# A change to a kernel

A Trainium2 kernel in raw Bass. Each change is traced through the code before it is run; then its result is given, and at the end why.

## The inputs

From the reference program:

~~~python
kernel_name = 'mk_vit_tower_d1_tok_img768_r4_baa32f'
~~~

The reference program's inputs, by name, type and shape:

~~~text
x: float32 [128, 3, 64, 64]
L0_tok_W: float32 [192, 768]
L0_tok_b: float32 [192]
L0_attn_W_attn: float32 [192, 576]
L0_attn_b_attn: float32 [576]
L0_attn_W_proj: float32 [192, 192]
L0_attn_b_proj: float32 [192]
L0_ffn_norm_scale: float32 [192]
L0_ffn_gate_w: float32 [16, 192]
L0_ffn_gate_b: float32 [16]
L0_ffn_mlp1_w: float32 [16, 768, 192]
L0_ffn_mlp1_b: float32 [16, 768]
L0_ffn_mlp2_w: float32 [16, 192, 384]
L0_ffn_mlp2_b: float32 [16, 192]
~~~

## The kernel

This version passes the check below. Parts that the changes do not touch are left out, as marked.

~~~python
import math
from contextlib import ExitStack
import numpy as np
import concourse.bass as bass
from concourse import mybir
ALU = mybir.AluOpType
ACT = mybir.ActivationFunctionType
AX_X = mybir.AxisListType.X
F32 = mybir.dt.float32
BF16 = mybir.dt.bfloat16
I32 = mybir.dt.int32
U32 = mybir.dt.uint32
P = 128
TOKENS = 2048
TILES = TOKENS // P
SEQ = 16
IMGS = P // SEQ
DIM = 192
HALF = DIM // 2
PATCH = 768
PCH = PATCH // P
HEADS, HD = 12, 16
HH = HEADS // 2
EXPERTS, TOPK = 16, 4
INNER = 384
ICH = INNER // P
# ... lines 27 to 33 left out
ROW = 212
W_AT, ID_AT = DIM, DIM + EXPERTS
EARLY, EARLY_TILES = 4, 10
FINAL = SLOTS - EARLY
TABLE_STEPS, EARLY_STEPS, EARLY_SOON = 29, 18, 8
GROUP = 32
PAIRS = P // GROUP
YCH = HEADS // (P // GROUP)
V_N = DIM + HD
STAGES = 7
PACKETS = 4
# ... lines 45 to 47 left out
EARLY_PAIRS = EARLY // 2
R_PAIRS = (SLOTS + 1) // 2
REST, LIN = INNER, 2 * INNER
LOADS_E = 7
# ... lines 52 to 96 left out
def build(nc, x, consts, w_tok, b_tok, w_qkv, b_qkv, w_proj, nscale, w_gate, b_gate,
          w1, b1, w2, b2, out):
    routed = nc.dram_tensor("routed_rows", (SPARE + P, ROW), F32, kind="Internal").ap()
    with ExitStack() as ctx:
        def sb(name, shape, dt=F32):
            return ctx.enter_context(nc.sbuf_tensor(name, shape, dt))
# ... lines 103 to 106 left out
        banks = [bank(f"bank{i}") for i in range(8)]
# ... lines 108 to 111 left out
        ident = const("ident")
# ... lines 113 to 119 left out
        b1_sb = sb("b1_sb", [2 * ICH * EXPERTS, P])
# ... lines 121 to 135 left out
        qk = sb("qk", [P, 2 * DIM])
        qT = sb("qT", [HALF, 2, P])
        k_spread_all = sb("k_spread", [P, 2, IMGS, HH * SEQ])
        k_spread = k_spread_all[0:HALF].rearrange("p c i (h k) -> p c (i h k)", h=HH).rearrange(
# ... lines 140 to 146 left out
        yT = sb("yT", [P, YCH, P])
# ... lines 148 to 151 left out
        packet = [sb(f"packet{i}", [P, ROW]) for i in range(PACKETS)]
        tT = sb("tT", [HALF + 1, 2, P])
        top_v, top_i = sb("top_v", [P, 8]), sb("top_i", [P, 8], U32)
        top_d, top_e, top_w = sb("top_d", [P, TOPK]), sb("top_e", [P, TOPK]), sb("top_w", [P, TOPK])
        esum, einv = sb("esum", [P, 1]), sb("einv", [P, 1])
        onehot = sb("onehot", [P, TOPK, EXPERTS])
        onehot_w = sb("onehot_w", [P, TOPK, EXPERTS])
        onehot_r = sb("onehot_r", [P, TOPK, EXPERTS])
        combT = sb("combT", [EXPERTS, P])
# ... lines 161 to 167 stand in the diff
        passed = sb("passed", [P, EXPERTS])
        of_tile = sb("of_tile", [P, 11])
        ends_at = sb("ends_at", [P, EXPERTS])
# ... lines 171 to 174 left out
        pad_to = sb("pad_to", [P, SLOTS], I32)
        table_i = sb("table_i", [1, 4, SLOTS], I32)
        ones_f = sb("ones_f", [P, EXPERTS])
        full_i, full_i2 = sb("full_i", [P, EXPERTS], I32), sb("full_i2", [P, EXPERTS], I32)
        full, fend, fjump = sb("full", [P, EXPERTS]), sb("fend", [P, EXPERTS]), sb("fjump", [P, EXPERTS])
        fpassed, fends_at, fjumped = (sb(n, [P, EXPERTS]) for n in ("fpassed", "fends_at", "fjumped"))
        of_early = sb("of_early", [P, 8])
# ... lines 182 to 188 left out
        rows += [a[:, 0:ROW] for a in (rope_c, rope_s, qk)]
# ... lines 190 to 193 left out
        row_to = sb("row_to", [P, NY], I32)
        gate_act = [k_spread_all[:, b].rearrange("p i a -> p (i a)")[:, 0:INNER] for b in range(2)]
        lin = [v_sb[:, b, 0:INNER] for b in range(2)]
        act_sb = [p_spread[:, ICH * b:ICH * (b + 1), :] for b in range(4)]
# ... lines 198 to 200 left out
        ps_e, ps_b = banks[0][:, 0:DIM], banks[0][:, 256:256 + DIM]
        ps_qk = banks[1][:, 0:2 * DIM]
        def turned(b, a, rows=HALF):
            return banks[b][0:rows, a:a + 2 * P].rearrange("p (c t) -> p c t", c=2)
        ps_yT = banks[2][:, 0:YCH * P].rearrange("p (c t) -> p c t", c=YCH)
        ps_r, ps_cnt = banks[2][:, 384:384 + EXPERTS], banks[2][:, 416:416 + EXPERTS]
        ps_qT, ps_g = turned(3, 0), banks[3][:, 256:256 + EXPERTS]
        ps_kT = turned(4, 0)
        ps_v, ps_p = banks[5][:, 0:DIM], banks[5][:, 256:256 + DIM]
# ... lines 210 to 216 stand in the diff
        ps_rT, ps_rT_early = [turned(4, 0, P), turned(5, 0, P)], [turned(4, 0, P), turned(4, 256, P)]
        ps_yo = [banks[6][:, 0:DIM], banks[7][:, 0:DIM]]
        consts_in, wtok_in, wqkv_in, wsmall_in = sem("consts_in"), sem("wtok_in"), sem("wqkv_in"), sem("wsmall_in")
        x_in = [sem("x_in0"), sem("x_in1")]
        experts_in, base_out, dump_out = sem("experts_in"), sem("base_out"), sem("dump_out")
        b1_turned = sem("b1_turned")
        setup_pool, setup_dve, setup_act = sem("setup_pool"), sem("setup_dve"), sem("setup_act")
        names = ("embedded h0_ready stats1_ready mv1_ready ve1_ready rstd1_ready xn_ready xn_turned xnT_ready "
                 "qk_done v_done rope_c_ready rope_s_ready qk_ready v_ready q_turned k_turned qT_ready k_spread_ready scores_done "
                 "half_s_ready sc1_ready rmax_ready sc2_ready prob_ready rsum_ready rinv_done rinv_ready p_pair_ready pT_ready "
                 "p_spread_ready pv_done yT_ready proj_done h1_ready stats2_ready mv2_ready "
                 "ve2_ready roots_ready base_ready gain_ready shift_ready normed_ready t_row_ready t_turned "
                 "tT_ready gated top_v_ready top_i_ready top_d_ready top_e_ready einv_ready top_w_ready "
                 "onehot_ready onehot_w_ready comb_ready token_ready chosen_ready ranked comb_turned "
                 "combT_ready b2_done base_full place_ready onehot_r_ready row_i_ready "
                 "chosen_before_ready").split()
        s = {n: sem(n) for n in names}
        scattered = [sem(f"scattered{i}") for i in range(PACKETS)]
        early_counted, early_step, early_turned, early_ready = (
            sem(n) for n in ("early_counted", "early_step", "early_turned", "early_ready"))
# ... lines 237 to 243 left out
        def wait(eng, semaphore, count):
            if not (isinstance(count, int) and count <= 0):
                eng.wait_ge(semaphore, count)
        def rows_out(t, buf):
            return (t - buf) * 16 * TOPK // PACKETS
# ... lines 249 to 251 left out
            for n in range(tiles + stages - 1):
                step(lambda k: n - k if 0 <= n - k < tiles else None,
                     lambda k, back=0: min(max(n - back - k + 1, 0), tiles), n)
# ... lines 255 to 261 stand in the diff
            def written_out(n):
                step(lambda k: n - k if 0 <= n - k < tiles else None,
                     lambda k, back=0: min(max(n - back - k + 1, 0), tiles), n)
            for n in range(begin, first):
                written_out(n)
            with eng.Fori(first, last - unroll + 1, unroll) as n0:
                for u in range(unroll):
                    step(lambda k: n0 + (u - k), lambda k, back=0: n0 + (u - k + 1 - back), u)
            for n in range(last, tiles + stages - 1):
# ... lines 271 to 275 left out
        def slots_of(pair, n):
            if pair is None:
# ... lines 278 to 282 left out
        def _(sp):
# ... lines 284 to 287 left out
            sp.dma_start(wqkv_sb[0:HALF], w_qkv).then_inc(wqkv_in, 16)
            sp.dma_start(wqkv_sb[HALF:HALF + 1, 1, :], b_qkv).then_inc(wqkv_in, 16)
            sp.dma_start(wproj_sb[:], w_proj).then_inc(wsmall_in, 16)
            sp.dma_start(nscale_bc[:], nscale.to_broadcast([P, DIM])).then_inc(wsmall_in, 16)
            sp.dma_start(wgate_sb[0:HALF], w_gate).then_inc(wsmall_in, 16)
            sp.dma_start(wgate_sb[HALF:HALF + 1, 1, :], b_gate).then_inc(wsmall_in, 16)
            sp.dma_start(b2_sb[:], b2).then_inc(wsmall_in, 16)
            sp.dma_start(b1_sb[:], b1[0].rearrange("e (c p) -> (e c) p", p=P)).then_inc(wsmall_in, 16)
# ... lines 296 to 299 left out
            def load_expert(e):
                one = bass.ds(e, 1)
                half, third = P // 2, P - HALF
                for to, col, c, at, rows_n, a, n in (
# ... lines 304 to 306 left out
                    sp.dma_start(w1_sb[to:to + rows_n, one, col:col + n], w1[at:at + rows_n, c, one, a:a + n]
                                 ).then_inc(experts_in, 16)
                sp.dma_start(w2_sb[:, bass.ds(e, 1)], w2[:, bass.ds(e, 1)]).then_inc(experts_in, 16)
            def store_base(t):
                wait(sp, s["base_full"], t + 1)
# ... lines 312 to 335 left out
            sp.wait_ge(early_ready, 1)
            sp.wait_ge(s["embedded"], TILES)
            for buf in range(PACKETS):
                sp.wait_ge(scattered[buf], 16 * TOPK * ((EARLY_TILES + PACKETS - 1 - buf) // PACKETS))
# ... lines 340 to 346 left out
            for buf in range(PACKETS):
                sp.wait_ge(scattered[buf], 16 * TOPK * TILES // PACKETS)
# ... lines 349 to 360 left out
        def _(pe):
            mm, turn = nc.tensor.matmul, nc.tensor.transpose
            def bank_free(*owed):
                for name, count in owed:
                    wait(pe, s[name], count)
            def embed(t, buf, loads):
                pe.wait_ge(x_in[buf], loads)
                for c in range(PCH):
                    last = mm(ps_e, x_sb[buf][:, c, :], wtok_sb[:, c, :], start=(c == 0), stop=(c == PCH - 1))
                last.then_inc(s["embedded"], 1)
            def turn_halves(t, dst, src, ready, done):
                pe.wait_ge(s[ready], t + 1)
                for c in range(2):
                    last = turn(dst[:, c, :], src[:, c * HALF:(c + 1) * HALF], ident)
                last.then_inc(s[done], 1)
            def rank(t):
                pe.wait_ge(s["chosen_ready"], t + 1)
                pe.wait_ge(s["chosen_before_ready"], t + 1)
                to = ranks_of(t)
                mm(to, before_bf[:], chosen[:], start=True, stop=False)
                mm(to, ones_bf[:], chosen_before[:], start=False, stop=True).then_inc(s["ranked"], 1)
                if t == EARLY_TILES:
# ... lines 383 to 389 stand in the diff
                mm(ps_qk, xnT[:, 1, :], wqkv_sb[:, 1, 0:2 * DIM], start=False, stop=True).then_inc(s["qk_done"], 1)
            def v_product(t):
                mm(ps_v, xnT[0:HALF, 0, :], wqkv_sb[0:HALF, 0, 2 * DIM:], start=True, stop=False)
                mm(ps_v, xnT[:, 1, :], wqkv_sb[:, 1, 2 * DIM:], start=False, stop=True).then_inc(s["v_done"], 1)
            def scores(t):
                pe.wait_ge(s["qT_ready"], t + 1)
                pe.wait_ge(s["k_spread_ready"], t + 1)
                n = HH * GROUP
                for c in range(2):
                    for j in range(PAIRS):
                        a = j * GROUP
                        last = mm(ps_s[a:a + GROUP, c * n:(c + 1) * n], qT[:, c, a:a + GROUP],
                                  k_spread[:, c, j].rearrange("p h i k -> p (h i k)"), start=True, stop=True)
                last.then_inc(s["scores_done"], 1)
            def project(t):
                pe.wait_ge(s["yT_ready"], t + 1)
                for c in range(YCH):
                    last = mm(ps_p, yT[:, c, :], wproj_sb[:, c, :], start=(c == 0), stop=(c == YCH - 1))
                last.then_inc(s["proj_done"], 1)
            def gate(t):
                pe.wait_ge(s["tT_ready"], t + 1)
                mm(ps_g, tT[0:HALF, 0, :], wgate_sb[0:HALF, 0, :], start=True, stop=False)
                mm(ps_g, tT[:, 1, :], wgate_sb[:, 1, :], start=False, stop=True).then_inc(s["gated"], 1)
            def experts_bias(t):
                pe.wait_ge(s["combT_ready"], t + 1)
                mm(bias_of(t), combT[:], b2_sb[:], start=True, stop=True).then_inc(s["b2_done"], 1)
            def values(t, buf):
                pe.wait_ge(s["p_spread_ready"], t + 1)
                for h in range(HEADS):
                    g, c = h % (P // GROUP), h // (P // GROUP)
                    last = mm(ps_yT[g * GROUP:(g + 1) * GROUP, c, :], v_sb[:, buf, h * HD:(h + 2) * HD],
                              p_spread[:, h, :], start=True, stop=True)
                last.then_inc(s["pv_done"], 1)
            def turn_rows(j, buf, count):
                pe.wait_ge(rows_in[buf], count)
                wait(pe, r["rT_ready"], j - 1)
                for c in range(2):
                    a = c * (DIM - P)
                    last = turn(ps_rT[buf % 2][:, c, :], rows[buf][:, a:a + P], ident)
                last.then_inc(r["rows_turned"], 1)
            def first_whole(j, buf, start):
# ... lines 431 to 435 left out
                for part, dst in enumerate((ps_glu[buf % 2], ps_lin[buf % 2])):
                    for c in range(ICH):
                        a = part * LIN + c * P
                        last = mm(dst[:, c * P:(c + 1) * P], w[:, a:a + P], t[:, part, :],
                                  start=(start and c == 0), stop=(not start and c == ICH - 1))
                return last
            def first_rest(j, buf, start):
# ... lines 443 to 448 left out
                for c in range(ICH):
                    for part, dst in enumerate(parts):
                        k = half * (1 - part)
                        last = mm(dst[:, c * P:(c + 1) * P], w[k:k + half, REST + c * P:REST + (c + 1) * P],
# ... lines 453 to 463 left out
            def second_layer(j, buf, expert):
                pe.wait_ge(r["act_ready"], j + 1)
                wait(pe, r["y_out_ready"], j - 1)
                for c in range(ICH):
                    last = mm(ps_yo[buf % 2], act_sb[buf % 4][:, c, :],
                              w2_sb[:, bass.ds(expert, 1), c, :].rearrange("p a f -> p (a f)"),
                              start=(c == 0), stop=(c == ICH - 1))
                last.then_inc(r["experts_done"], 1)
            def expert_of(j):
                return pe.value_load(table_i[0:1, 0, bass.ds(j, 1)], min_val=0, max_val=EXPERTS - 1)
            def turn_early(pair):
                for j in (2 * pair, 2 * pair + 1):
                    pe.wait_ge(rows_in[j], 16)
                    wait(pe, r["rT_ready"], 2 * pair)
                    for c in range(2):
                        a = c * (DIM - P)
                        last = turn(ps_rT_early[j % 2][:, c, :], rows[j][:, a:a + P], ident)
                    last.then_inc(r["rows_turned"], 1)
            def second_early(pair):
                experts = [expert_of(j) for j in (2 * pair, 2 * pair + 1)]
                for j, expert in zip((2 * pair, 2 * pair + 1), experts):
                    if j == 1:
                        pe.wait_ge(table_ready, 1)
# ... lines 487 to 493 stand in the diff
                    turn_halves(tile(1), ps_xT, xn, "xn_ready", "xn_turned")
                if tile(2) is not None:
                    bank_free(("qT_ready", seen(2, 1)), ("top_i_ready", seen(5, 1)))
                    turn_halves(tile(2), ps_qT, qk[:, 0:DIM], "qk_ready", "q_turned")
                    bank_free(("k_spread_ready", seen(2, 1)))
                    turn_halves(tile(2), ps_kT, qk[:, DIM:2 * DIM], "qk_ready", "k_turned")
# ... lines 500 to 506 stand in the diff
                    qk_product(tile(1))
                if tile(6) is not None:
                    bank_free(("place_ready", seen(6, 1)), ("yT_ready", seen(3, 1)))
                    if tile(6) >= TILES - 2:
                        bank_free(("h1_ready", TILES))
                    rank(tile(6))
                    if tile(6) == TILES - 1:
                        mm(ps_cnt_late, ones_bf[:], chosen[:], start=True, stop=False)
# ... lines 515 to 532 stand in the diff
                    embed(t, par, 16 * (t // 2 + 1) if isinstance(t, int) else (t - par) * 8 + 16)
                if isinstance(tile(0), int) and tile(0) == 0:
                    pe.wait_ge(consts_in, 16)
                    pe.wait_ge(wqkv_in, 32)
# ... lines 537 to 539 left out
                    pe.wait_ge(setup_dve, 3)
                if tile(5) is not None:
                    bank_free(("top_i_ready", seen(5, 1)), ("qT_ready", seen(2)))
                    gate(tile(5))
                if tile(2) is not None:
                    bank_free(("sc1_ready", seen(2, 1)), ("combT_ready", seen(6)))
                    scores(tile(2))
                if tile(6) is not None:
                    bank_free(("base_full", seen(6, 1)), ("h0_ready", seen(0)))
                    if tile(6) >= TILES - 3:
                        bank_free(("tT_ready", seen(5)))
                    if tile(6) == TILES - 1:
                        first_end(0, 0)
                        bank_free(("top_i_ready", TILES))
                        first_layer(1, 1, False)
                    experts_bias(tile(6))
                if tile(1) is not None:
                    bank_free(("v_ready", seen(1, 1)), ("h1_ready", seen(4)))
# ... lines 558 to 571 stand in the diff
            unrolled(STAGES, TILES, step)
            turn_early(1)
            first_layer(2, 2, True)
            pe.wait_ge(s["combT_ready"], TILES)
            pe.wait_ge(table_step, TABLE_STEPS)
            for i, a in enumerate((0, 1, 2, 10)):
                mm(ps_tab[:, i * FINAL:(i + 1) * FINAL], of_tile[0:FINAL, a:a + 1], ident[0:FINAL, 0:FINAL],
                   start=True, stop=True)
            mm(ps_valid, of_tile[0:FINAL, 3:4].to_broadcast([FINAL, P]), ident[0:FINAL, 0:FINAL],
               start=True, stop=True).then_inc(table_turned, 1)
            first_layer(3, 3, False)
            pe.wait_ge(s["base_full"], TILES)
# ... lines 584 to 586 left out
            for j in (EARLY, EARLY + 1):
                turn_rows(j, j, 16)
            def r_step(pair, seen, n):
                for i, (j, buf) in enumerate(slots_of(pair(1), n - 1)):
                    first_layer(j, buf, i == 0)
                if isinstance(pair(2), int) and pair(2) < EARLY_PAIRS:
                    experts = []
                else:
                    experts = [expert_of(j) for j, buf in slots_of(pair(2), n - 2)]
# ... lines 596 to 601 left out
        def _(act):
            def copy(dst, src):
                return nc.scalar.activation(dst, src, ACT.Copy)
            for tile_T in (xnT, tT):
                act.wait_ge(setup_pool, 1)
                copy(tile_T[HALF:HALF + 1, 1, :], ones_bf[HALF:HALF + 1, :]).then_inc(setup_act, 1)
            def move(t, dst, src, done, free, ready):
                act.wait_ge(s[done], t + 1)
                wait(act, s[free], t)
                copy(dst, src).then_inc(s[ready], 1)
            def spread_keys(t):
                act.wait_ge(s["k_turned"], t + 1)
                wait(act, s["scores_done"], t)
                for h in range(HH):
                    last = nc.scalar.activation(
                        k_spread[:, :, :, h], ps_kT.rearrange("p c (j i k) -> p c j i k", j=PAIRS, i=2),
                        ACT.Copy, scale=const("head", HALF)[:, h:h + 1])
                last.then_inc(s["k_spread_ready"], 1)
            def spread_probs(t):
                act.wait_ge(s["pT_ready"], t + 1)
                wait(act, s["pv_done"], t)
                for j in range(PAIRS):
                    a = j * GROUP
                    last = copy(p_spread[a:a + GROUP, :, a:a + GROUP], pT[a:a + GROUP])
                last.then_inc(s["p_spread_ready"], 1)
            def gate(j, buf):
                b = buf % 2
                act.wait_ge(r["first_done"], j + 1)
                wait(act, r["act_ready"], j - 1)
                for c in range(ICH):
                    a = c * P
                    last = nc.scalar.activation(gate_act[b][:, a:a + P], ps_glu[b][:, a:a + P], ACT.Silu,
                                                bias=w1_now[b][:, GLU_B + c:GLU_B + c + 1], scale=ALPHA)
                last.then_inc(r["gate_ready"], 1)
            def copy_w1(j, buf, expert):
                wait(act, r["first_done"], j - 1)
                wait(act, r["gate_ready"], j - 1)
                wait(act, r["lin_ready"], j - 1)
                copy(w1_now[buf % 2][:], w1_sb[:, bass.ds(expert, 1), :].rearrange("p a f -> p (a f)")
                     ).then_inc(r["w1_ready"], 1)
# ... lines 642 to 644 left out
            def note_weight(j, buf, expert):
                wait(act, r["y_out_ready"], j - NX + 1)
                nc.scalar.activation(row_w[:, buf:buf + 1], rows[buf][:, bass.ds(expert + W_AT, 1)], ACT.Copy,
                                     scale=1.0 / ALPHA).then_inc(r["noted"], 1)
            def experts_early(pair):
                return [act.value_load(table_i[0:1, 0, bass.ds(j, 1)], min_val=0, max_val=EXPERTS - 1)
                        for j in (2 * pair, 2 * pair + 1)]
            def turned_early(pair):
                for j in (2 * pair, 2 * pair + 1):
                    act.wait_ge(r["rows_turned"], 2 * pair + 2)
                    copy(rT[j % 2][:], ps_rT_early[j % 2]).then_inc(r["rT_ready"], 1)
            def step(tile, seen, n):
                if tile(3) is not None:
# ... lines 658 to 662 left out
                if tile(1) is not None:
                    move(tile(1), xnT[0:HALF], ps_xT, "xn_turned", "v_done", "xnT_ready")
                if tile(2) is not None:
                    move(tile(2), qT[:], ps_qT, "q_turned", "scores_done", "qT_ready")
                    t = tile(2)
# ... lines 668 to 692 stand in the diff
                    act.wait_ge(s["gain_ready"], t + 1)
                    wait(act, s["t_row_ready"], t)
                    nc.scalar.activation(normed[:], h1[:], ACT.Identity, bias=shift[:, 0:1], scale=roots[:, 0:1]
                                         ).then_inc(s["normed_ready"], 1)
                    nc.scalar.activation(h0[:, t, :], h1[:], ACT.Identity, bias=shift[:, 1:2], scale=gain[:]
                                         ).then_inc(s["base_ready"], 1)
                if tile(5) is not None:
                    t = tile(5)
# ... lines 701 to 708 stand in the diff
            copy_w1(2, 2, experts[2])
            turned_early(1)
            gate(1, 1)
            copy_w1(3, 3, experts[3])
            for j in range(EARLY):
                note_weight(j, j, experts[j])
            gate(2, 2)
            gate(3, 3)
            act.wait_ge(table_ready, 1)
            new = [(j, j) for j in (EARLY, EARLY + 1)]
            experts = experts_early(EARLY_PAIRS)
            for at, e in zip(new, experts):
                copy_w1(*at, e)
            for at in new:
                turned_rows(*at)
            for at, e in zip(new, experts):
                note_weight(*at, e)
            def r_step(pair, seen, n):
                new, old = slots_of(pair(0), n), slots_of(pair(1), n - 1)
                experts = [act.value_load(table_i[0:1, 0, bass.ds(j, 1)], min_val=0, max_val=EXPERTS - 1)
                           for j, buf in new]
                for at in old[0:1]:
                    gate(*at)
                for at, e in list(zip(new, experts))[0:1 if old else 2]:
# ... lines 733 to 744 left out
        def _(dve):
# ... lines 746 to 748 left out
            V.tensor_copy(before_bf[:], const("before")).then_inc(setup_dve, 1)
            V.tensor_copy(head_i[:], const("heads"))
            V.tensor_copy(token_i[:], const("token")).then_inc(setup_dve, 1)
# ... lines 752 to 754 left out
            V.tensor_scalar(nscale_bc[:], nscale_bc[:], T_SCALE, None, ALU.mult).then_inc(setup_dve, 1)
            dve.wait_ge(setup_dve, 3)
# ... lines 757 to 760 left out
            def embed_add(t):
                dve.wait_ge(s["embedded"], t + 1)
                V.tensor_tensor(h0_of(t), ps_e, btok_bc[:], ALU.add).then_inc(s["h0_ready"], 1)
            def embed_stats(t):
                dve.wait_ge(s["h0_ready"], t + 1)
# ... lines 766 to 776 left out
            def rope_products(t):
# ... lines 778 to 785 left out
                V.tensor_tensor(rope_s[:].rearrange("p (h f u) -> p h f u", h=2 * HEADS, u=2),
                                view[:, :, :, ::-1], sin, ALU.mult).then_inc(s["rope_s_ready"], 1)
            def rope_add(t):
                dve.wait_ge(s["rope_s_ready"], t + 1)
                wait(dve, s["k_turned"], t)
                V.tensor_tensor(qk[:], rope_c[:], rope_s[:], ALU.add).then_inc(s["qk_ready"], 1)
# ... lines 792 to 797 left out
            def score_second(t):
                of_pair = ps_s.rearrange("p (h i k) -> p h i k", h=HEADS, i=2)
                dve.wait_ge(s["half_s_ready"], t + 1)
                V.scalar_tensor_tensor(sc1[:], of_pair[:, :, 1], const("own")[:, 1:2], half_s[:], ALU.mult, ALU.add
                                       ).then_inc(s["sc1_ready"], 1)
            def score_max(t):
                dve.wait_ge(s["sc1_ready"], t + 1)
# ... lines 805 to 832 left out
            def attn_add(t):
                dve.wait_ge(s["proj_done"], t + 1)
                wait(dve, s["base_ready"], t)
                wait(dve, s["normed_ready"], t)
                V.tensor_tensor(h1[:], ps_p, h0_of(t), ALU.add).then_inc(s["h1_ready"], 1)
            def attn_stats(t):
                dve.wait_ge(s["h1_ready"], t + 1)
                alone(dve)
                V.bn_stats(stats2[:], h1[:]).then_inc(s["stats2_ready"], 1)
            def attn_aggr(t):
# ... lines 843 to 845 left out
            def norm2(t):
                dve.wait_ge(s["normed_ready"], t + 1)
                wait(dve, scattered[t % PACKETS], rows_out(t, t % PACKETS))
                V.tensor_tensor(packet[t % PACKETS][:, 0:DIM], normed[:], nscale_bc[:], ALU.mult
                                ).then_inc(s["t_row_ready"], 1)
            def top_max(t):
                dve.wait_ge(s["gated"], t + 1)
                alone(dve)
                V.max(top_v[:], ps_g).then_inc(s["top_v_ready"], 1)
            def top_index(t):
                dve.wait_ge(s["top_v_ready"], t + 1)
                alone(dve)
                V.max_index(top_i[:], top_v[:], ps_g).then_inc(s["top_i_ready"], 1)
# ... lines 859 to 861 left out
            def mark_experts(t):
                dve.wait_ge(s["top_i_ready"], t + 1)
# ... lines 864 to 881 left out
            def combine(t):
                dve.wait_ge(s["onehot_w_ready"], t + 1)
                V.tensor_reduce(packet[t % PACKETS][:, W_AT:W_AT + EXPERTS], onehot_w[:].rearrange("p k e -> p e k"), AX_X, ALU.add
                                ).then_inc(s["comb_ready"], 1)
            def note_token(t):
                V.tensor_copy(packet[t % PACKETS][:, ID_AT:ID_AT + 1].bitcast(I32), token_i[:, t:t + 1]
                              ).then_inc(s["token_ready"], 1)
            def place_all(t):
# ... lines 890 to 892 left out
                V.tensor_tensor(place[:], ranks_of(t), const("region"), ALU.add).then_inc(s["place_ready"], 1)
                V.tensor_tensor(chosen_before[:], chosen_before[:], chosen[:], ALU.add
                                ).then_inc(s["chosen_before_ready"], 1)
            def place_chosen(t):
                dve.wait_ge(s["place_ready"], t + 1)
# ... lines 898 to 907 stand in the diff
                dve.wait_ge(s["b2_done"], t + 1)
                dve.wait_ge(s["base_ready"], t + 1)
                bt = base[:, bass.ds(t, 1), :].rearrange("p a d -> p (a d)")
                V.tensor_tensor(bt, bt, bias_of(t), ALU.add).then_inc(s["base_full"], 1)
            def linear(j, buf):
# ... lines 913 to 915 left out
                V.tensor_tensor(lin[b].rearrange("p (c t) -> p c t", c=ICH),
                                ps_lin[b][:, 0:INNER].rearrange("p (c t) -> p c t", c=ICH),
                                w1_now[b][:, LIN_B:LIN_B + ICH].unsqueeze(2).to_broadcast([P, ICH, P]), ALU.add
# ... lines 919 to 929 left out
            def weigh(j, buf):
# ... lines 931 to 933 left out
                V.scalar_tensor_tensor(row_to[:, buf % NY:buf % NY + 1], rows[buf][:, ID_AT:ID_AT + 1].bitcast(I32),
# ... lines 935 to 939 left out
            def etab(needs, op, *args):
                if needs:
                    dve.wait_ge(early_step, needs)
                op(*args).then_inc(early_step, 1)
                early_made[0] += 1
            e_column = [of_early[:, i:i + 1] for i in range(8)]
            def early_counts():
                dve.wait_ge(early_counted, 1)
                dve.wait_ge(s["ranked"], EARLY_TILES + 2)
                etab(0, V.tensor_scalar, full_i[:], ps_full, 0.0, None, ALU.add)
                etab(1, V.tensor_scalar, full_i2[:], full_i[:], P.bit_length() - 1, None, ALU.logical_shift_right)
                etab(2, V.tensor_copy, full[:], full_i2[:])
                etab(3, V.tensor_tensor_scan, fend[:], ones_f[:], full[:], 0.0, ALU.mult, ALU.add)
                etab(3, V.tensor_scalar, fjump[:], full[:], -float(P), float(REGION), ALU.mult, ALU.add)
                etab(4, V.tensor_scalar, fpassed[:], fend[:], const("tile_e"), None, ALU.is_le)
                etab(4, V.tensor_scalar, fends_at[:], fend[:], const("next_e"), None, ALU.is_equal)
                etab(4, V.tensor_scalar, capped[:, 1:EXPERTS + 1], fend[:], float(EARLY), float(P), ALU.min, ALU.mult)
                assert early_made[0] == EARLY_SOON
            def early_table():
# ... lines 959 to 967 left out
                etab(14, V.tensor_copy, pad_to[:, 0:EARLY], zero_row[:, 0:EARLY])
                assert early_made[0] == EARLY_STEPS
            def early_done():
                dve.wait_ge(early_turned, 1)
                V.tensor_copy(table_i[:, :, 0:EARLY], ps_etab.rearrange("p (a j) -> p a j", a=4)).then_inc(early_ready, 1)
            def first_biases():
                dve.wait_ge(b1_turned, 1)
                dve.wait_ge(experts_in, 16 * LOADS_E * EXPERTS)
                b1_now = ps_b1.rearrange("p (e g c) -> p e g c", e=EXPERTS, g=2)
                V.tensor_scalar(w1_sb[:, :, GLU_B:GLU_B + ICH], b1_now[:, :, 0], ALPHA, None, ALU.mult).then_inc(setup_dve, 1)
                V.tensor_scalar(w1_sb[:, :, LIN_B:LIN_B + ICH], b1_now[:, :, 1], 1.0, None, ALU.add).then_inc(setup_dve, 1)
            def step(tile, seen, n):
# ... lines 980 to 985 stand in the diff
                at(6, top_weights)
                at(3, prob_inverse)
                at(3, prob_inverse_own)
# ... lines 989 to 991 left out
                at(6, combine)
                at(6, note_token)
                at(1, rope_products)
# ... lines 995 to 1011 stand in the diff
                at(0, embed_stats)
                at(5, top_max)
                at(0, embed_aggr)
# ... lines 1015 to 1069 left out
            V.tensor_copy(table_i[:, :, EARLY:SLOTS], ps_tab.rearrange("p (a j) -> p a j", a=4)).then_inc(table_ready, 1)
# ... lines 1071 to 1089 left out
        def _(pool):
# ... lines 1091 to 1095 left out
            for buf in packet:
# ... lines 1097 to 1106 left out
            def scatter(t, k0, k1):
                buf = t % PACKETS
                pool.wait_ge(s["row_i_ready"], t + 1)
                pool.wait_ge(s["comb_ready"], t + 1)
                pool.wait_ge(s["token_ready"], t + 1)
# ... lines 1112 to 1118 stand in the diff
                alone(pool)
                G.indirect_dma_start(out=routed, out_offset=bass.IndirectOffsetOnAxis(
                    ap=head_i[:, i:i + 1].bitcast(U32), axis=0),
                    in_=zero_row[:], in_offset=None).then_inc(added[i], 16)
# ... lines 1123 to 1146 left out
            def step(tile, seen, n):
                late, now = n - STAGES, n - STAGES + 1
                drained = n > TILES + 2
                if tile(3) is not None and n < TILES:
                    normalise(tile(3))
                if 0 <= late and not drained:
                    scatter(late, 2, TOPK)
                if tile(4) is not None:
                    attn_roots(tile(4))
                if tile(0) is not None:
                    embed_root(tile(0))
                if 2 <= n < 2 + ADDS:
# ... lines 1159 to 1165 stand in the diff
            pool.wait_ge(base_out, 16 * TILES)
            pool.wait_ge(dump_out, 16)
            pool.wait_ge(table_ready, 1)
            def r_step(tile, seen, n):
                if tile(2) is not None:
# ... lines 1171 to 1175 left out
                    if isinstance(j, int) and j == EARLY:
# ... lines 1177 to 1187 left out
                    G.indirect_dma_start(out=out, out_offset=bass.IndirectOffsetOnAxis(
                        ap=row_to[:, b % NY:b % NY + 1].bitcast(U32), axis=0),
# ... lines 1190 to 1234 left out
~~~

## The check

Each version is built for the chip and then run in the instruction-level simulator with its race detector on. The run must end, and the outputs must be finite and agree with the reference within bounds. A version can fail by a data race, a semaphore race, a deadlock, NaN or inf, wrong values, a read of memory that it has not written, or a refusal by the build. The simulator fills memory that was never written with NaN and refuses most reads of bytes that still belong to an earlier tile.

## Change 1, to the kernel above

~~~diff
--- before.py
+++ after.py
@@ -161,7 +161,7 @@
         chosen = sb("chosen", [P, EXPERTS], BF16)
         chosen_before = sb("chosen_before", [P, EXPERTS], BF16)
         place = sb("place", [P, EXPERTS])
-        row_i = [sb(f"row_i{i}", [P, TOPK], I32) for i in range(2)]
+        row_i = [sb(f"row_i{i}", [P, TOPK], I32) for i in range(PACKETS)]
         cnt = sb("cnt", [P, EXPERTS])
         cnt_i, cnt_i2 = sb("cnt_i", [P, EXPERTS], I32), sb("cnt_i2", [P, EXPERTS], I32)
         ntile, tend = sb("ntile", [P, EXPERTS]), sb("tend", [P, EXPERTS])
@@ -210,7 +210,8 @@
         ps_xT, ps_tT = turned(6, 0), turned(6, 256)
         ps_s, ps_cT = banks[7][:, 0:HEADS * GROUP], banks[7][0:EXPERTS, 384:384 + P]
         ps_b_late, ps_r_late, ps_cnt_late = banks[6][:, 0:DIM], banks[5][:, 0:EXPERTS], banks[5][:, 32:32 + EXPERTS]
-        ps_full, ps_etab = banks[2][:, 432:432 + EXPERTS], banks[1][0:1, 0:4 * EARLY]
+        ps_full, ps_etab = banks[2][:, 432:432 + EXPERTS], banks[4][0:1, 256:256 + 4 * EARLY]
+        ps_r_drain, ps_cT_drain = banks[1][:, 0:EXPERTS], banks[6][0:EXPERTS, 0:P]
         ps_tab, ps_valid = banks[7][0:1, 0:4 * FINAL], banks[7][:, 384:384 + FINAL]
         ps_b1 = banks[4][:, 0:2 * ICH * EXPERTS]
         ps_glu, ps_lin = [banks[0], banks[1]], [banks[2], banks[3]]
@@ -255,7 +256,9 @@
         def bias_of(t):
             return ps_b_late if t >= TILES - 3 else ps_b
         def ranks_of(t):
-            return ps_r_late if t >= TILES - 2 else ps_r
+            return ps_r_late if t >= TILES - 2 else ps_r_drain if t >= TILES - 5 else ps_r
+        def turned_weights_of(t):
+            return ps_cT_drain if TILES - 5 <= t < TILES - 3 else ps_cT
         def pipeline(eng, stages, tiles, step, unroll, looped=None, begin=0):
             first = -(-stages // unroll) * unroll
             last = first + ((looped or tiles) - first) // unroll * unroll
@@ -383,7 +386,7 @@
                     mm(ps_full, ones_bf[:], chosen_before[:], start=True, stop=True).then_inc(early_counted, 1)
             def turn_weights(t):
                 pe.wait_ge(s["comb_ready"], t + 1)
-                turn(ps_cT, packet[t % PACKETS][:, W_AT:W_AT + EXPERTS], ident).then_inc(s["comb_turned"], 1)
+                turn(turned_weights_of(t), packet[t % PACKETS][:, W_AT:W_AT + EXPERTS], ident).then_inc(s["comb_turned"], 1)
             def qk_product(t):
                 pe.wait_ge(s["xnT_ready"], t + 1)
                 mm(ps_qk, xnT[0:HALF, 0, :], wqkv_sb[0:HALF, 0, 0:2 * DIM], start=True, stop=False)
@@ -487,7 +490,75 @@
                         pe.wait_ge(pad_to_ready, 1)
                     second_layer(j, j, expert)
             pe.wait_ge(wtok_in, 16)
+            def drain_ranks(t):
+                bank_free(("place_ready", t), ("rope_s_ready", TILES))
+                rank(t)
+            def drain_weights(t):
+                bank_free(("combT_ready", t), ("tT_ready", t + 2) if t < TILES - 3 else ("sc1_ready", TILES))
+                turn_weights(t)
+            def drain_project(t):
+                bank_free(("h1_ready", t), ("v_ready", TILES))
+                project(t)
+            def drain_turn(t):
+                bank_free(("tT_ready", t), ("xnT_ready", TILES), ("combT_ready", min(t - 1, TILES - 3)))
+                turn_halves(t, ps_tT, packet[t % PACKETS], "t_row_ready", "t_turned")
+            def drain_gate(t):
+                bank_free(("top_i_ready", t), ("qT_ready", TILES))
+                gate(t)
+            def drain_bias(t):
+                bank_free(("base_full", t), ("h0_ready", TILES))
+                if t >= TILES - 3:
+                    bank_free(("tT_ready", t + 2))
+                experts_bias(t)
+            def drain_values(t):
+                bank_free(("yT_ready", t), ("place_ready", TILES - 5))
+                values(t, t % 2)
+            def drain(n):
+                last = TILES - 1
+                if n == TILES + 1:
+                    bank_free(("qT_ready", last), ("top_i_ready", last - 3))
+                    turn_halves(last, ps_qT, qk[:, 0:DIM], "qk_ready", "q_turned")
+                    bank_free(("k_spread_ready", last))
+                    turn_halves(last, ps_kT, qk[:, DIM:2 * DIM], "qk_ready", "k_turned")
+                    drain_turn(last - 3)
+                    drain_ranks(last - 4)
+                    drain_project(last - 2)
+                    drain_gate(last - 3)
+                    drain_weights(last - 4)
+                    bank_free(("sc1_ready", last), ("combT_ready", last - 4))
+                    scores(last)
+                    pe.wait_ge(early_step, 1)
+                    drain_values(last - 1)
+                    drain_bias(last - 4)
+                elif n == TILES + 2:
+                    drain_turn(last - 2)
+                    drain_ranks(last - 3)
+                    drain_project(last - 1)
+                    drain_values(last)
+                    drain_weights(last - 3)
+                    bank_free(("k_spread_ready", TILES))
+                    turn(ps_b1, b1_sb[:], ident[0:2 * ICH * EXPERTS, 0:2 * ICH * EXPERTS]).then_inc(b1_turned, 1)
+                    pe.wait_ge(early_step, EARLY_STEPS)
+                    for i in range(4):
+                        turned = mm(ps_etab[:, i * EARLY:(i + 1) * EARLY], of_early[0:EARLY, i:i + 1],
+                                    ident[0:EARLY, 0:EARLY], start=True, stop=True)
+                    turned.then_inc(early_turned, 1)
+                    drain_gate(last - 2)
+                    drain_project(last)
+                    drain_bias(last - 3)
+                else:
+                    drain_turn(last - 1)
+                    drain_ranks(last - 2)
+                    drain_weights(last - 2)
+                    drain_gate(last - 1)
+                    drain_bias(last - 2)
+                    pe.wait_ge(early_ready, 1)
+                    pe.wait_ge(setup_dve, 5)
+                    pe.wait_ge(experts_in, 16 * LOADS_E * EXPERTS)
+                    turn_early(0)
             def step(tile, seen, n):
+                if TILES < n < TILES + 4:
+                    return drain(n)
                 par = n % 2
                 if tile(1) is not None:
                     bank_free(("xnT_ready", seen(1, 1)), ("tT_ready", seen(5, 1)))
@@ -500,7 +571,7 @@
                 if tile(5) is not None:
                     bank_free(("tT_ready", seen(5, 1)), ("xnT_ready", seen(1)))
                     if tile(5) == TILES - 1:
-                        bank_free(("base_full", TILES - 2))
+                        bank_free(("base_full", TILES - 2), ("combT_ready", TILES - 3))
                     turn_halves(tile(5), ps_tT, packet[tile(5) % PACKETS], "t_row_ready", "t_turned")
                 if tile(1) is not None:
                     bank_free(("rope_s_ready", seen(1, 1)))
@@ -515,18 +586,9 @@
                         mm(ps_cnt_late, ones_bf[:], chosen_before[:], start=False, stop=True).then_inc(counted, 1)
                     bank_free(("combT_ready", seen(6, 1)), ("sc1_ready", seen(2, 1)))
                     turn_weights(tile(6))
-                if n == TILES + 2:
-                    bank_free(("k_spread_ready", TILES))
-                    turn(ps_b1, b1_sb[:], ident[0:2 * ICH * EXPERTS, 0:2 * ICH * EXPERTS]).then_inc(b1_turned, 1)
                 if tile(4) is not None:
                     bank_free(("h1_ready", seen(4, 1)), ("v_ready", seen(1, 1)))
                     project(tile(4))
-                if n == TILES + 2:
-                    pe.wait_ge(early_step, EARLY_STEPS)
-                    for i in range(4):
-                        last = mm(ps_etab[:, i * EARLY:(i + 1) * EARLY], of_early[0:EARLY, i:i + 1], ident[0:EARLY, 0:EARLY],
-                                  start=True, stop=True)
-                    last.then_inc(early_turned, 1)
                 if tile(0) is not None:
                     t = tile(0)
                     bank_free(("h0_ready", seen(0, 1)), ("base_full", seen(6, 1)))
@@ -558,14 +620,7 @@
                     v_product(tile(1))
                 if tile(3) is not None:
                     bank_free(("yT_ready", seen(3, 1)), ("place_ready", seen(6)))
-                    if n == TILES + 1:
-                        pe.wait_ge(early_step, 1)
                     values(tile(3), (n - 3) % 2)
-                if n == TILES + 3:
-                    pe.wait_ge(early_ready, 1)
-                    pe.wait_ge(setup_dve, 5)
-                    pe.wait_ge(experts_in, 16 * LOADS_E * EXPERTS)
-                    turn_early(0)
                 if n == TILES + 4:
                     bank_free(("place_ready", TILES - 2), ("base_full", TILES - 3))
                     first_begin(0, 0)
@@ -668,25 +723,41 @@
                     act.wait_ge(s["v_done"], t + 1)
                     wait(act, s["pv_done"], t - 1)
                     copy(v_sb[:, t % 2, 0:DIM], ps_v).then_inc(s["v_ready"], 1)
-                if tile(5) is not None:
-                    move(tile(5), tT[0:HALF], ps_tT, "t_turned", "gated", "tT_ready")
-                if tile(4) is not None:
-                    move(tile(4), yT[:], ps_yT, "pv_done", "proj_done", "yT_ready")
-                if tile(2) is not None:
-                    spread_keys(tile(2))
-                if tile(6) is not None:
-                    move(tile(6), combT[:], ps_cT, "comb_turned", "b2_done", "combT_ready")
-                if n == TILES + 3:
-                    act.wait_ge(early_ready, 1)
-                    act.wait_ge(setup_dve, 5)
-                    act.wait_ge(experts_in, 16 * LOADS_E * EXPERTS)
-                    experts = experts_early(0)
-                    for j in range(2):
-                        copy_w1(j, j, experts[j])
-                if n == TILES + 4:
-                    turned_early(0)
-                if tile(3) is not None:
-                    spread_probs(tile(3))
+                last = TILES - 1
+                def turn_t():
+                    if tile(5) is not None:
+                        move(tile(5), tT[0:HALF], ps_tT, "t_turned", "gated", "tT_ready")
+                def turn_y(t):
+                    move(t, yT[:], ps_yT, "pv_done", "proj_done", "yT_ready")
+                def turn_comb():
+                    if tile(6) is not None:
+                        move(tile(6), combT[:], turned_weights_of(tile(6)), "comb_turned", "b2_done", "combT_ready")
+                if n <= TILES:
+                    turn_t()
+                    if tile(4) is not None:
+                        turn_y(tile(4))
+                    if tile(2) is not None:
+                        spread_keys(tile(2))
+                    turn_comb()
+                    if tile(3) is not None:
+                        spread_probs(tile(3))
+                elif n == TILES + 1:
+                    turn_y(last - 2)
+                    turn_t()
+                    spread_keys(last)
+                    spread_probs(last - 1)
+                    turn_comb()
+                elif n == TILES + 2:
+                    turn_y(last - 1)
+                    turn_t()
+                    spread_probs(last)
+                    turn_y(last)
+                    turn_comb()
+                else:
+                    turn_t()
+                    turn_comb()
+                    if n == TILES + 4:
+                        turned_early(0)
                 if tile(4) is not None:
                     t = tile(4)
                     act.wait_ge(s["shift_ready"], t + 1)
@@ -701,8 +772,14 @@
                     act.wait_ge(s["top_d_ready"], t + 1)
                     wait(act, s["top_w_ready"], t)
                     nc.scalar.activation(top_e[:], top_d[:], ACT.Exp, accum_out=esum[:]).then_inc(s["top_e_ready"], 1)
+                if n == TILES + 3:
+                    act.wait_ge(early_ready, 1)
+                    act.wait_ge(setup_dve, 5)
+                    act.wait_ge(experts_in, 16 * LOADS_E * EXPERTS)
+                    copy_w1(0, 0, experts_early(0)[0])
                 if n == TILES + 4:
                     nc.scalar.activation(spare_w[:], spare_w[:], ACT.Silu)
+                    copy_w1(1, 1, experts_early(0)[1])
             unrolled(STAGES, TILES, step)
             gate(0, 0)
             experts = experts_early(0) + experts_early(1)
@@ -898,10 +975,9 @@
                 V.tensor_tensor(onehot_r[:], onehot[:], place[:].unsqueeze(1).to_broadcast(pke), ALU.mult
                                 ).then_inc(s["onehot_r_ready"], 1)
             def place_sum(t):
-                buf = t % 2
+                buf = t % PACKETS
                 dve.wait_ge(s["onehot_r_ready"], t + 1)
-                if t >= 2:
-                    dve.wait_ge(scattered[(t - 2) % PACKETS], rows_out(t + PACKETS - 2, (t - 2) % PACKETS))
+                wait(dve, scattered[buf], rows_out(t, buf))
                 with nc.allow_low_precision("row numbers are whole"):
                     V.tensor_reduce(row_i[buf][:], onehot_r[:], AX_X, ALU.add).then_inc(s["row_i_ready"], 1)
             def add_bias(t):
@@ -980,6 +1056,10 @@
                 def at(stage, work, *buf):
                     if tile(stage) is not None:
                         work(tile(stage), *buf)
+                if n == TILES + 3:
+                    at(4, attn_add)
+                    at(4, attn_stats)
+                    at(4, attn_aggr)
                 at(6, mark_experts)
                 at(6, choose_experts)
                 at(3, prob_sum)
@@ -995,17 +1075,24 @@
                 at(3, turn_probs)
                 if n == TILES + 1:
                     early_counts()
+                if n > TILES + 1:
+                    at(6, place_all)
+                    at(6, place_chosen)
+                    at(6, place_sum)
                 if n == TILES + 2:
                     early_table()
                 if n == TILES + 3:
                     first_biases()
-                at(4, attn_add)
-                at(4, attn_stats)
-                at(6, place_all)
-                at(4, attn_aggr)
+                if n < TILES + 3:
+                    at(4, attn_add)
+                    at(4, attn_stats)
+                    if n < TILES + 2:
+                        at(6, place_all)
+                    at(4, attn_aggr)
                 at(1, rope_add)
-                at(6, place_chosen)
-                at(6, place_sum)
+                if n < TILES + 2:
+                    at(6, place_chosen)
+                    at(6, place_sum)
                 if n == TILES + 2:
                     early_done()
                 at(0, embed_add)
@@ -1112,7 +1199,7 @@
                 alone(pool)
                 for k in range(k0, k1):
                     G.indirect_dma_start(out=routed, out_offset=bass.IndirectOffsetOnAxis(
-                        ap=row_i[t % 2][:, k:k + 1].bitcast(U32), axis=0),
+                        ap=row_i[t % PACKETS][:, k:k + 1].bitcast(U32), axis=0),
                         in_=packet[buf][:], in_offset=None).then_inc(scattered[buf], 16)
             def clear_head(i):
                 pool.wait_ge(setup_dve, 3)
@@ -1159,7 +1246,9 @@
                     clear_head(n - 2)
                 if 0 <= now and not drained:
                     pool.wait_ge(s["pv_done"], tile(3) + 1)
-                    scatter(now, 0, 2 if n < TILES + 2 else TOPK)
+                    scatter(now, 0, 2)
+                if n == TILES + 3:
+                    scatter(late, 2, TOPK)
                 if drained:
                     scatter(now, 0, TOPK)
             unrolled(STAGES, TILES, step)
~~~

### Trace

1. Hunks in order. TILES=16, last=15, PACKETS=4, STAGES=7, n runs 0..21, tile(k)=n-k.
- `row_i`: 2 to 4 buffers.
- `ps_etab` moves from bank 1 to bank 4, columns 256:272. New `ps_r_drain` (bank 1, 0:16), `ps_cT_drain` (bank 6, 16 partitions, 0:128).
- `ranks_of`: t=11..13 go to bank 1. `turned_weights_of`: t=11,12 go to bank 6.
- PE: `drain(n)` replaces the step for n=17,18,19; values(15) and project(15) move into n=18.
- PE n=20: extra wait `combT_ready` 13.
- PE: old b1, etab and early blocks removed from the step.
- ACT: reordered per n; `copy_w1(0)` to the end of n=19, `copy_w1(1)` to the end of n=20.
- DVE: `place_sum` wait changed; stage 4 and placement reordered for n>=18.
- Pool: `row_i[t % 4]`; tile 12's scatter split.

2. Removed blocks and their waits. The b1 turn keeps `k_spread_ready` 16, etab keeps `early_step`, `turn_early(0)` keeps its three waits, values(14) keeps `early_step` 1. Every stage is present: turn and gate 12,13,14; ranks, weights, bias 11,12,13; project 13,14,15; values 14,15; scores 15. `values(t, t % 2)` equals the old `(n - 3) % 2`. ACT `turn_y` runs for 13,14,15 once each. `last` in drain is not clobbered, since the etab loop uses `turned`.

3. Pool. n=18: late=11 gets k 2..3, now=12 gets k 0..1 after `pv_done` 16. n=19: drained, so `scatter(12, 2, 4)` then `scatter(13, 0, 4)`. Each tile has four DMAs, 64 per tile. `place_sum(t)` waits `(t-buf)*16`: t=12 needs scattered[0]>=192, tiles 0,4,8 complete. `norm2(12)` writes packet 0 under the same count, and tile 12's DMAs follow `row_i_ready` 13, so no later increment can fill it.

4. Deadlock at n=17? PE order: q/k turn(15), turn(12), rank(11), project(13), gate(12), weights(11), scores(15), values(14), bias(11). ACT order: qT(15), v(15), yT(13), tT(12), keys(15), probs(14), combT(11). yT(13) needs values(13) from n=16. project(13) follows. probs(14) needs `turn_probs(14)` on DVE n=17, whose scores came at n=16. combT(11) needs weights(11), which waits `tT_ready` 13, given by tT(12) earlier on ACT. values(14) waits `early_step` 1; `early_counts` waits `ranked` 12, from rank(11), already issued. No cycle.

5. Deadlock at n=18? PE: turn(13) waits `combT_ready` 12 (ACT n=17). rank(12) waits `place_ready` 12 (DVE n=17) and choose(12). project(14) needs yT(14), first of the hunk on ACT. values(15) needs probs(15), from DVE `turn_probs(15)` and, through Pool's `normalise` only for n<16. weights(12) waits `tT_ready` 14. ACT yT(15) waits `pv_done` 16 and `proj_done` 15, both ahead of weights(12) on PE, then combT(12). DVE: place_all(12) waits rank(12); place_sum(12) needs tile 8's scatter, finished at Pool n=15. `early_table` precedes attn_add(14); PE etab waits only on it. `early_done` waits `early_turned`, issued before gate(13). project(15) waits `h1_ready` 15 from attn_add(14), which comes before `early_done`. bias(12) waits `base_full` 12 and combT(12). The chain advances.

6. Deadlock at n=19,20? DVE starts with attn_add(15): `proj_done` 16, `base_ready` and `normed_ready` 15 from ACT's tail of n=18, which needs roots(14) on Pool n=18, issued before the `pv_done` 16 wait. PE turn(14) waits norm2(14), whose place in the DVE step is left out. rank(13), weights(13) follow DVE. Pool n=19 runs attn_roots(15) before both scatters. place_sum(13) needs tile 9, long done. ACT `copy_w1(0)` waits `setup_dve` 5 from `first_biases`, which needs only `b1_turned` and DMAs. At n=20 `turned_early(0)` needs `turn_early(0)` (PE n=19); `copy_w1(1)` has waits of count 0 and precedes `first_layer(1)` at PE n=21. `first_begin(0,0)` needs copy 0, done.

7. Bank 1. ps_qk's last reader gives `rope_s_ready` 16 (rope_s is the later product), waited in `drain_ranks`. rank(12), rank(13) wait `place_ready` t. The next writer is ps_glu[1] in `first_layer(1, 1)` at n=21; n=20 waits `place_ready` 14, covering place_all(13).

8. Bank 6. weights(11) writes after `tT_ready` 13, so ACT has read tT(12); xnT was closed by `xnT_ready` 16. turn(13) waits `combT_ready` 12; weights(12) waits `tT_ready` 14; turn(14) waits min(13,13)=13, covering combT(12). bias(13) into `ps_b_late` waits `tT_ready` 15, and `combT_ready` 14 inside. turn(15) waits `base_full` 14. Each PE write is behind the prior reader.

9. Bank 7. scores(15) waits `sc1_ready` 15, `combT_ready` 11 (tile 10 was the last in ps_cT). weights(13) returns to ps_cT after `sc1_ready` 16 and `combT_ready` 13.

10. Bank 2. values(14) waits `yT_ready` 14, `place_ready` 11 (tile 10, last in ps_r) and `early_step` 1 (ps_full read). ACT reads yT(14) after `pv_done` 15. Could ACT's read of yT(13) collide with the DVE read of ps_full? The Trainium skill, "PSUM — Partial Sum Buffer", counts two engines reading one bank and quadrant as a collision. `early_counts` waits `ranked` 12; rank(11) follows turn(12) but precedes project(13). Before the change rank(11) waited `yT_ready` seen(3,1)=14 at n=17, ordering ACT's yT(13) read before `ranked` 12. `drain_ranks` waits only `place_ready` and `rope_s_ready`, so that direct link is gone.

11. Another chain? rank(11) waits `chosen_ready` 12 (DVE n=17), `place_ready` 11, and earlier on PE `qT_ready` 15, `k_spread_ready` 15, `tT_ready` 12, `combT_ready` 11, `t_row_ready` 13. All ACT events there belong to n=16 or before; norm2(12) rests on normed(12), ACT n=16. yT(13) is an ACT n=17 instruction. On DVE before `early_counts`: prob_sum(14) waits `prob_ready` 15, presumably the tile(3) block at the top of ACT n=17 (left out), which precedes yT(13). `turn_probs(14)` may wait `p_spread_ready` 14, probs(13), ACT n=16. attn_add(13), which follows project(13), comes after `early_counts`. In the other direction, yT(13) waits `pv_done` 14 and `proj_done` 13, neither behind `early_step`. So `V.tensor_scalar(full_i, ps_full)` reading bank 2 columns 432:448 and `copy(yT, ps_yT)` reading bank 2 columns 0:384, both on all 128 partitions, have no printed ordering. The explicit `ranked` wait of EARLY_TILES+2 in `early_counts` has the shape of a guard for exactly this, and it no longer carries yT(13).

12. Bank 4. The b1 turn writes 0:96, etab writes 256:272 in the same step; DVE reads etab in `early_done` after `early_turned`, and b1 in `first_biases` later. `turn_early(0)` waits `early_ready` and `setup_dve` 5. Ordered. Bank 5: project(15) is read before rank(14), by `h1_ready` 16. Banks 0 and 3 keep their waits.

13. Weighing. No deadlock, space, value or legality fault was found. The one open fault is the pair of reads on bank 2 at n=17, ACT against DVE, with no semaphore path between them in the printed lines. It is read against read on disjoint columns, so it counts only as a bank conflict. The forecast is a PSUM bank conflict reported as a data race, with a pass as the alternative.

Verdict before the run: it fails with a data race (chance of passing: 42 in 100).

### Result

The version failed with a data race.

~~~text
PsumBankConflict: PSUM bank conflict (core 0): DVE READ(bank2) and the earlier Activation READ(bank2) both use PSUM bank 2, partitions 0-31, and nothing orders them: the earlier instruction is Activation instruction #286 and engine DVE is only synchronized with Activation instructions through #283.
Prior Instruction I-6096 : ACT Activation wait:S[proj_done]>=13 out=[dt.float32@yT_set:[[384, 128], [1, 384]]] in=[dt.float32@bank2_set:[[512, 128], [1, 384]], 0, 1, 0] func=ActivationFunctionType.Copy  update:S[yT_ready]++1
Current Instruction I-9101 : DVE TensorScalarPtr wait:S[ranked]>=12 out=[dt.int32@full_i_set:[[16, 128], [1, 16]]] in=[dt.float32@bank2_set+432:[[512, 128], [1, 16]], 0] op0=AluOpType.add reverse0=False op1=AluOpType.bypass reverse1=False apply_transpose=False is_tensor_scalar_addr=False is_scalar_tensor_tensor=False is_tensor_tensor_scan=False negate_second_output=False  update:S[early_step]++1
~~~

## Trying a fix

Steps 10 and 11 found this: Activation #286, `proj_done` >= 13, is yT(13) reading `bank2`; DVE I-9101 reads `ps_full` after `ranked` >= 12. `rank(11)` can again carry `yT_ready` 14, so `drain_ranks` gets that wait; `project(13)` needs it on PE anyway.

~~~diff
--- before.py
+++ after.py
@@ -492,5 +492,5 @@
             pe.wait_ge(wtok_in, 16)
             def drain_ranks(t):
-                bank_free(("place_ready", t), ("rope_s_ready", TILES))
+                bank_free(("place_ready", t), ("rope_s_ready", TILES), ("yT_ready", TILES - 2))
                 rank(t)
             def drain_weights(t):
~~~

`ranked` 12 now follows the end of yT(13), so the DVE read of `ps_full` is ordered behind it; yT(14) stays behind `early_step` 1. No cycle shows: yT(13) needs values(13), project(12) and the q turn of tile 15, all issued on PE before rank(11). The left-out softmax block ahead of it on ACT likely needs only earlier DVE work. A second conflict hidden at n=18 to 20 is the main risk; the printed waits cover banks 1, 4, 6 and 7. Chance of passing: 77 in 100.

The patched version passed the check.

The pass confirms that the missing order was the `yT_ready` link; the patched version was not run on a chip. The patch cures the fault. It gives up the overlap of rank(11), which now uses bank 1, with the copy of yT(13); for t=12 and 13 the wait for 14 is already met. Issuing `drain_ranks(last - 4)` after `drain_project(last - 2)` should carry the same order, but that form was not run. The guess about the left-out softmax block was not tested alone.

## Why change 1 failed

The deciding rule is in the Trainium skill, "PSUM — Partial Sum Buffer": two engines may not use one bank and quadrant at once, even read against read on disjoint columns. Before the change, rank's `bank_free` wait on `yT_ready` carried that order through `ranked` to DVE.

On a chip (not run), overlapping reads would raise `PSUM_COLLISION` and mostly return wrong data, according to that page.

The trace in hindsight. Steps 10 and 11 decided it: they found the lost `yT_ready` 14 wait on rank(11) and named both reads with the right columns.

Step 1 is false in saying that values(15) moves into n=18: it already ran there as `values(tile(3), ...)` with tile(3) = 15, and its place within the step changes; project(15) does move, from n=19. Step 5's sentence on Pool's `normalise` is unfinished: Pool does not run it for tile 15, since `n < TILES` is false at n=18.

Steps 5, 6 and 11 rested on left-out lines; step 11 guessed the source of `prob_ready` 15. The message settles step 11's doubt: no unseen chain reaches #286. It also settles step 13's doubt that read against read counts. The patched version's pass bears out the finding of no deadlock, there with the wait restored.

To carry over. When a stage moves to another PSUM bank and its `bank_free` waits are rewritten, list which other engines relied on that stage's completion semaphore to carry the dropped wait. Check again every pair of accesses by two engines to one quadrant of the old bank, read against read and disjoint columns included.
